# A change to a kernel

A Trainium2 kernel in Tile for eight cores. Each change is traced through the code before it is run; then its result is given, and at the end why.

## The inputs

From the reference program:

~~~python
kernel_name = 'mk_recurrent_d1_jaxref_r8_f9e0ab'
_drawn_inputs = setup_float32
def setup_float32(seed: int=0):
    np.random.seed(seed)
    _w = jnp.asarray
    def _L0_attn_setup():
        import jax, jax.numpy as jnp
        import numpy as np
        B, S, D, H = (2, 256, 128, 16)
        HD = D // H
        key = jax.random.key(0)
        ks = jax.random.split(key, 5)
        x = jax.random.normal(ks[0], (B, S, D), dtype=jnp.float32)
        qk_w = jax.random.normal(ks[1], (D, 2 * D), dtype=jnp.float32) * 0.02
        qk_b = jnp.zeros((2 * D,), dtype=jnp.float32)
        v_w = jax.random.normal(ks[2], (D, D), dtype=jnp.float32) * 0.02
        cproj_w = jax.random.normal(ks[3], (D, D), dtype=jnp.float32) * 0.02
        resid_gain = jnp.ones((1, H, 1, 1), dtype=jnp.float32)
        skip_gain = jnp.ones((1, H, 1, 1), dtype=jnp.float32)
        centre_gain = jnp.ones((1, H, 1, 1), dtype=jnp.float32)
        return {'x': x, 'qk_w': qk_w, 'qk_b': qk_b, 'v_w': v_w, 'cproj_w': cproj_w, 'resid_gain': resid_gain, 'skip_gain': skip_gain, 'centre_gain': centre_gain}
    _L0_attn_in = _L0_attn_setup()
    def _L0_ffn_setup():
        import jax, jax.numpy as jnp
        import numpy as np
        CAPACITY_FACTOR = 1.25
        key = jax.random.key(0)
        k1, k2, k3, k4 = jax.random.split(key, 4)
        B, S, D, E, H = (2, 256, 128, 16, 512)
        inputs = jax.random.normal(k1, (B, S, D), dtype=jnp.float32)
        gate_w = jax.random.normal(k2, (E, D), dtype=jnp.float32) / np.float32(np.sqrt(D))
        w1 = jax.random.normal(k3, (E, D, H), dtype=jnp.float32) / np.float32(np.sqrt(D))
        w2 = jax.random.normal(k4, (E, H, D), dtype=jnp.float32) / np.float32(np.sqrt(H))
        return {'inputs': inputs, 'gate_w': gate_w, 'w1': w1, 'w2': w2}
    _L0_ffn_in = _L0_ffn_setup()
    _d = {'L0_attn_x': _L0_attn_in['x'], 'L0_attn_qk_w': _L0_attn_in['qk_w'], 'L0_attn_qk_b': _L0_attn_in['qk_b'], 'L0_attn_v_w': _L0_attn_in['v_w'], 'L0_attn_cproj_w': _L0_attn_in['cproj_w'], 'L0_attn_resid_gain': _L0_attn_in['resid_gain'], 'L0_attn_skip_gain': _L0_attn_in['skip_gain'], 'L0_attn_centre_gain': _L0_attn_in['centre_gain'], 'L0_ffn_gate_w': _L0_ffn_in['gate_w'], 'L0_ffn_w1': _L0_ffn_in['w1'], 'L0_ffn_w2': _L0_ffn_in['w2']}
    _x0 = _d['L0_attn_x']
    _d['L0_attn_x'] = jax.random.normal(jax.random.fold_in(jax.random.key(0), 1), (4, 512, 128), dtype=_x0.dtype)
    del _x0
    return _d
def setup_float32(seed=0):
    import zlib
    import numpy as np
    out = dict(_drawn_inputs(seed))
    spreads = {'L0_attn_qk_b': (0.0, 0.8),
     'L0_attn_resid_gain': (1.0, 0.6),
     'L0_attn_skip_gain': (1.0, 0.6),
     'L0_attn_centre_gain': (1.0, 0.6)}
    factors = {'L0_attn_qk_w': 8.0,
     'L0_attn_v_w': 8.0,
     'L0_attn_cproj_w': 8.0,
     'L0_ffn_gate_w': 8.0,
     'L0_ffn_w1': 8.0,
     'L0_ffn_w2': 8.0}
    for name, (base, spread) in spreads.items():
        noise = np.random.default_rng([zlib.crc32(name.encode()), seed]).standard_normal(out[name].shape)
        drawn = base * np.exp(spread * noise) if base else spread * noise
        out[name] = jnp.asarray(drawn.astype(out[name].dtype))
    for name, factor in factors.items():
        out[name] = (out[name] * factor).astype(out[name].dtype)
    return out
def setup_inputs():
    return {k: jnp.asarray(v).astype(jnp.bfloat16) for k, v in setup_float32(0).items()}
~~~

## The kernel

This version passes the check below.

~~~python
import ml_dtypes
import numpy as np
import concourse.bass as bass
from concourse import mybir
AF = mybir.ActivationFunctionType
ALU = mybir.AluOpType
AX = mybir.AxisListType
BF = mybir.dt.bfloat16
FH = mybir.dt.float16
F32 = mybir.dt.float32
NPBF = ml_dtypes.bfloat16
SCALE = float(1.0 / np.sqrt(8.0))
NEG = -30000.0
CAP = 160
GROUPS = [list(range(8))]
def input_shard_spec():
    ex = ("core_a", "core_b", "hbm")
    return {
        "L0_attn_x": (("core_a", "core_b"), None, None),
        "L0_ffn_w1": (ex, None, None),
        "L0_ffn_w2": (ex, None, None),
    }
def _const_b2():
    linc = (np.arange(128)[:, None] <= np.arange(128)[None, :]).astype(float)
    onesu = np.tile((np.arange(32)[None, :] // 8 == np.arange(4)[:, None]).reshape(1, 128), (128, 1)).astype(float)
    row = np.arange(128)
    c8, e8 = row // 16, row % 16
    colf, ef = np.arange(256) // 16, np.arange(256) % 16
    tabs = []
    for ch in range(2):
        tabs.append(((ef[None, :] == e8[:, None]) & ((c8 + 8 * ch)[:, None] < colf[None, :])).astype(float))
    exph = np.zeros((128, 128))
    exph[:16] = (np.arange(128)[None, :] // 8 == np.arange(16)[:, None])
    ew = np.tile(16.0 - np.arange(16), (128, 1))
    return np.concatenate([onesu, linc, ew, exph, tabs[0], tabs[1]], axis=1).astype(NPBF)
def _const_f32():
    p = np.arange(128)
    um = np.stack([((p % 32) // 8 == u) for u in range(4)], 1).astype(np.float32)
    sl = np.zeros((128, 20), np.float32)
    for R in range(8):
        for e in range(2):
            sl[:, 2 * R + e] = 322 * R + 161 * e + 1 + p
    for j in range(4):
        R = 2 * j + p // 64
        e = (p % 64) // 32
        sl[:, 16 + j] = 322 * R + 161 * e + 129 + p % 32
    out = np.zeros((8, 128, 282), np.float32)
    j = np.arange(256)
    for R in range(8):
        out[R, :, 0:4] = um
        out[R, :, 4:24] = sl - 1288.0
        out[R, :, 24] = 2576.0 - 322 * R
        out[R, :, 25] = 322 * R - 1288.0
        out[R, :, 26:282] = 1.0 / (4 * (j // 2) + 2 * (R % 2) + j % 2 + 1.0)
    return out
def _const_half():
    out = np.zeros((2, 128, 64 + 256 + 64))
    k = np.arange(128)[:, None]
    c = np.arange(64)[None, :]
    for r in range(2):
        ok = k <= 4 * (c // 2) + 2 * r + c % 2
        out[r, :, 0:64] = np.where(ok, 0.0, NEG)
        out[r, :, 64:128] = ok
        out[r, :, 128:320] = 1.0
        for t in range(2):
            out[r, :, 320 + 32 * t:352 + 32 * t] = (k == 4 * np.arange(32)[None, :] + 2 * r + t)
    return out.astype(NPBF)
def _slot_row():
    s = np.arange(320)
    return np.tile(161 * (s // 160) + s % 160 + 1, (128, 1)).astype(np.float16)
def kernel(tc, ins, outs):
    nc = tc.nc
    V, S, G, T = nc.vector, nc.scalar, nc.gpsimd, nc.tensor
    ET = mybir.EngineType
    x, out = ins["L0_attn_x"], outs[0]
    tab_b2 = nc.inline_tensor(_const_b2(), name="tab_btwo")
    tab_f = nc.inline_tensor(_const_f32(), name="tab_f")
    tab_h = nc.inline_tensor(_const_half(), name="tab_h")
    tab_i = nc.inline_tensor(_slot_row(), name="tab_i")
    with (
        tc.sbuf_pool(name="sb", bufs=1) as sb,
        tc.sbuf_pool(name="pp", bufs=6) as pp,
        tc.psum_pool(name="psc", bufs=2) as psc,
        tc.psum_pool(name="pac", bufs=1) as pac,
        tc.psum_pool(name="pg", bufs=3) as pg,
        tc.manual_schedule(engines={ET.PE, ET.Activation, ET.DVE, ET.SP}),
    ):
        def gps(shape, dt=F32):
            return pg.tile(shape, dt, name="g", tag="g")
        def tt(name, shape, dt=F32):
            return sb.tile(shape, dt, name=name)
        xb = tt("xb", [128, 4, 128], BF)
        nc.sync.dma_start(out=xb[:], in_=x[0].rearrange("(j p) d -> p j d", p=128))
        gw = tt("gw", [16, 128], BF)
        nc.scalar.dma_start(out=gw[:], in_=ins["L0_ffn_gate_w"][:, :])
        qkw = tt("qkw", [128, 256], BF)
        nc.sync.dma_start(out=qkw[:], in_=ins["L0_attn_qk_w"][:, :])
        cc2 = tt("cc2", [128, 912], BF)
        nc.sync.dma_start(out=cc2[:, 0:400], in_=tab_b2[:, 0:400])
        qbr = tt("qbr", [1, 128], BF)
        nc.sync.dma_start(out=qbr[:], in_=ins["L0_attn_qk_b"][0:128].rearrange("(o f) -> o f", o=1))
        w1 = tt("w1", [128, 2, 512], BF)
        nc.sync.dma_start(out=w1[:], in_=ins["L0_ffn_w1"][:].rearrange("e d h -> d e h"))
        nc.sync.dma_start(out=cc2[:, 400:912], in_=tab_b2[:, 400:912])
        w2 = tt("w2", [128, 2, 4, 128], BF)
        nc.sync.dma_start(out=w2[:], in_=ins["L0_ffn_w2"][:].rearrange("e (p c) d -> p e c d", c=4))
        pid_sp = nc.sync.partition_id()
        cf = tt("cf", [128, 282])
        nc.sync.dma_start(out=cf[:], in_=tab_f[bass.ds(pid_sp, 1)].rearrange("o p f -> (o p) f"))
        ch = tt("ch", [128, 384], BF)
        nc.sync.dma_start(out=ch[:], in_=tab_h[bass.ds(pid_sp % 2, 1)].rearrange("o p f -> (o p) f"))
        vw = tt("vw", [128, 128], BF)
        nc.sync.dma_start(out=vw[:], in_=ins["L0_attn_v_w"][:, :])
        ci = tt("ci", [128, 320], FH)
        nc.sync.dma_start(out=ci[:], in_=tab_i[:, :])
        cp = tt("cp", [128, 128], BF)
        nc.sync.dma_start(out=cp[:], in_=ins["L0_attn_cproj_w"][:, :])
        gains = tt("gains", [16, 3], BF)
        with nc.allow_non_contiguous_dma(reason="16 gains"):
            for i, n in enumerate(["resid", "skip", "centre"]):
                nc.sync.dma_start(out=gains[:, i:i + 1], in_=ins[f"L0_attn_{n}_gain"][0, :, 0, :])
        xq = tt("xq", [128, 2, 128], BF)
        nc.sync.dma_start(
            out=xq[:],
            in_=x[0].rearrange("(m r t) d -> m r t d", r=2, t=2)[:, bass.ds(pid_sp % 2, 1), :, :].rearrange("m r t d -> m (r t) d"),
        )
        onesu, linc, ew = cc2[:, 0:128], cc2[:, 128:256], cc2[:, 256:272]
        exph = cc2[0:16, 272:400]
        ttab = [cc2[:, 400:656], cc2[:, 656:912]]
        maskneg, mu = ch[:, 0:64], ch[:, 64:320]
        sel = ch[:, 320:384]
        slid, crr2, cadd, rq = cf[:, 4:24], cf[:, 24:25], cf[:, 25:26], cf[:, 26:282]
        dum = tt("dum", [128, 512], BF)
        V.memset(dum[:], 0.0)
        warm = tt("warm", [128, 2], F32)
        V.memset(warm[:], 0.0)
        S.activation(warm[:, 1:2], warm[:, 0:1], AF.Exp)
        dps = psc.tile([128, 2, 512], F32, name="sc")
        def heat(n):
            for _ in range(n):
                T.matmul(dps[:, 0, :], lhsT=dum[:, 0:128], rhs=dum[:], start=True, stop=True, skip_group_check=True)
        onesb = tt("onesb", [128, 128], BF)
        V.memset(onesb[:], 1.0)
        identt = tt("identt", [128, 128], BF)
        G.affine_select(identt[:], onesb[:], pattern=[[-1, 128]], compare_op=ALU.is_equal, fill=0.0, base=0, channel_multiplier=1)
        ident = identt[:]
        pid_v = nc.vector.partition_id()
        r_v = pid_v % 2
        b_v = pid_v // 2
        vp = tt("vp", [128, 16, 160], BF)
        V.memset(vp[:], 0.0)
        heat(5)
        xt_ps = gps([128, 512], BF)
        for j in range(4):
            T.transpose(xt_ps[:, 128 * j:128 * j + 128], xb[:, j, :], ident)
        gwt_ps = gps([128, 16], BF)
        T.transpose(gwt_ps[:], gw[:], ident[0:16, 0:16])
        gwt = tt("gwt", [128, 16], BF)
        S.activation(gwt[:], gwt_ps[:], AF.Copy)
        xt = tt("xt", [128, 512], BF)
        S.activation(xt[:], xt_ps[:], AF.Copy)
        st = tt("st", [128, 4, 6])
        mv = tt("mv", [128, 4, 2])
        for j in range(4):
            V.bn_stats(st[:, j, :], xb[:, j, :])
        sg_ps = gps([128, 16])
        T.matmul(sg_ps[:], lhsT=onesb[:], rhs=gwt[:], start=True, stop=True)
        heat(1)
        lg = gps([128, 4, 16])
        for j in range(4):
            T.matmul(lg[:, j, :], lhsT=xt[:, 128 * j:128 * j + 128], rhs=gwt[:], start=True, stop=True)
        heat(6)
        for j in range(4):
            V.bn_aggr(mv[:, j, :], st[:, j, :])
        mus = tt("mus", [128, 4, 16])
        lgc, lmax, lz = tt("lgc", [128, 4, 16]), tt("lmax", [128, 4]), tt("lz", [128, 4, 16])
        eqw, val = tt("eqw", [128, 4, 16], BF), tt("val", [128, 4], BF)
        ve, rs, ya, yb, nmr = tt("ve", [128, 4]), tt("rs", [128, 4]), tt("ya", [128, 4]), tt("yb", [128, 4]), tt("nmr", [128, 4])
        V.tensor_scalar(ve[:], mv[:, :, 1], 1e-5, None, op0=ALU.add)
        V.tensor_scalar(rs[:].bitcast(mybir.dt.int32), ve[:].bitcast(mybir.dt.int32), -0.5, float(0x5F3759DF), op0=ALU.mult, op1=ALU.add)
        V.tensor_tensor(
            mus[:], sg_ps[:].unsqueeze(1).to_broadcast([128, 4, 16]), mv[:, :, 0:1].to_broadcast([128, 4, 16]), op=ALU.mult,
        )
        V.scalar_tensor_tensor(ya[:], rs[:], -0.5, rs[:], op0=ALU.mult, op1=ALU.mult)
        V.tensor_tensor(lgc[:], lg[:], mus[:], op=ALU.subtract)
        V.tensor_tensor(yb[:], ya[:], ve[:], op=ALU.mult)
        V.tensor_reduce(lmax[:], lgc[:], axis=AX.X, op=ALU.max)
        V.scalar_tensor_tensor(rs[:], yb[:], 1.5, rs[:], op0=ALU.add, op1=ALU.mult)
        V.tensor_tensor(lz[:], lgc[:], lmax[:].unsqueeze(2).to_broadcast([128, 4, 16]), op=ALU.subtract)
        V.scalar_tensor_tensor(eqw[:], lz[:], 0.0, ew.unsqueeze(1).to_broadcast([128, 4, 16]), op0=ALU.is_ge, op1=ALU.mult)
        V.scalar_tensor_tensor(ya[:], rs[:], -0.5, rs[:], op0=ALU.mult, op1=ALU.mult)
        V.tensor_reduce(val[:], eqw[:], axis=AX.X, op=ALU.max)
        V.tensor_tensor(yb[:], ya[:], ve[:], op=ALU.mult)
        V.scalar_tensor_tensor(rs[:], yb[:], 1.5, rs[:], op0=ALU.add, op1=ALU.mult)
        vall = tt("vall", [128, 8, 4], BF)
        with tc.collective(replica_groups=GROUPS, shared_outs=[vall[:]], sems=1, stream="a") as cc:
            inc = cc.remote_dma_broadcast_einops(vall[:], val[:], remote_sem=cc.sems[0], repeat="R p f -> S p R f")
            cc.wait_inc(cc.sems[0], inc, acquire=[vall[:]])
        V.scalar_tensor_tensor(nmr[:], mv[:, :, 0], -1.0, rs[:], op0=ALU.mult, op1=ALU.mult)
        xn = tt("xn", [128, 4, 128], BF)
        for j in range(3):
            V.tensor_scalar(xn[:, j, :], xb[:, j, :], mv[:, j, 0:1], rs[:, j:j + 1], op0=ALU.subtract, op1=ALU.mult)
        S.activation(xn[:, 3, :], xb[:, 3, :], AF.Identity, bias=nmr[:, 3:4], scale=rs[:, 3:4])
        qw4 = tt("qw4", [128, 4, 4, 32], BF)
        bq4 = tt("bq4", [1, 4, 4, 32], BF)
        um4 = onesu.rearrange("p (u c) -> p u c", u=4).unsqueeze(2)
        G.tensor_tensor(
            qw4[:], qkw[:, 0:128].rearrange("p (g c) -> p g c", g=4).unsqueeze(1).to_broadcast([128, 4, 4, 32]),
            um4.to_broadcast([128, 4, 4, 32]), op=ALU.mult,
        )
        G.tensor_tensor(
            bq4[:], qbr[:].rearrange("p (g c) -> p g c", g=4).unsqueeze(1).to_broadcast([1, 4, 4, 32]),
            um4[0:1].to_broadcast([1, 4, 4, 32]), op=ALU.mult,
        )
        mine = tt("mine", [128, 2, 128], BF)
        V.tensor_copy(mine[:], xn[:, bass.ds(r_v * 2, 2), :])
        xall = tt("xall", [128, 8, 256], BF)
        with tc.collective(replica_groups=GROUPS, shared_outs=[xall[:]], sems=1, stream="b") as cc:
            inc = cc.remote_dma_broadcast_einops(xall[:], mine[:].rearrange("p a b -> p (a b)"), remote_sem=cc.sems[0], repeat="R p f -> S p R f")
            cc.wait_inc(cc.sems[0], inc, acquire=[xall[:]])
        xnu_ps = gps([128, 512], BF)
        xnt_ps = gps([128, 512], BF)
        k_ps = gps([128, 128])
        qa_ps = psc.tile([128, 2, 512], F32, name="sc")[:, 0, :]
        qb_ps = pac.tile([128, 512], F32, name="acc")
        def qdst(u):
            return (qa_ps if u % 2 else qb_ps)[:, 256 * (u // 2):256 * (u // 2) + 256]
        for u in (0, 2, 1, 3):
            T.matmul(qdst(u), lhsT=bq4[:, u].rearrange("p g c -> p (g c)"), rhs=onesb[0:1, :].unsqueeze(1).to_broadcast([1, 2, 128]), start=(u < 2), stop=False, skip_group_check=True)
        T.transpose(xnt_ps[:, 0:128], xn[:, 0, :], ident)
        xnt = tt("xnt", [128, 512], BF)
        S.activation(xnt[:, 0:128], xnt_ps[:, 0:128], AF.Copy)
        for j in range(4):
            T.transpose(xnu_ps[:, 128 * j:128 * j + 128], xn[:, j, :], ident)
        T.matmul(k_ps[:], lhsT=qkw[:, 128:256], rhs=xnt[:, 0:128], start=True, stop=True)
        kt = tt("kt", [128, 512], BF)
        S.activation(kt[:, 0:128], k_ps[:], AF.Copy)
        m16 = tt("m16", [128, 16, 16], BF)
        V.tensor_tensor(
            m16[:].rearrange("p (b k) e -> p b k e", b=4),
            vall[:].rearrange("p (b r) k -> p b r k", r=2)[:, :, 0, :].unsqueeze(3).to_broadcast([128, 4, 4, 16]),
            ew.unsqueeze(1).unsqueeze(1).to_broadcast([128, 4, 4, 16]), op=ALU.is_equal,
        )
        m16f = m16[:].rearrange("p c e -> p (c e)")
        xqt = tt("xqt", [128, 128, 2], BF)
        V.tensor_copy(xqt[:], xnu_ps[:].rearrange("p (m r t) -> p m r t", r=2, t=2)[:, :, bass.ds(r_v, 1), :].rearrange("p m r t -> p m (r t)"))
        xqt2 = xqt[:].rearrange("p m t -> p (m t)")
        tot_ps = dps[:, 1, 0:2]
        for c in range(2):
            T.matmul(tot_ps[:, c:c + 1], lhsT=m16f[:, 128 * c:128 * c + 128], rhs=onesb[:, 0:1], start=True, stop=True)
        tots = tt("tots", [128, 2], BF)
        V.tensor_copy(tots[:], tot_ps)
        for u in (0, 2, 1, 3):
            T.matmul(qdst(u), lhsT=qw4[:, u].rearrange("p g c -> p (g c)"), rhs=xqt2, start=False, stop=True, skip_group_check=True)
        cnt = gps([128, 256])
        T.matmul(cnt[:], lhsT=linc, rhs=m16f, start=True, stop=False)
        for c in range(2):
            T.matmul(cnt[:], lhsT=tots[:, c:c + 1].to_broadcast([128, 128]), rhs=ttab[c], start=False, stop=(c == 1))
        for j in range(1, 4):
            T.transpose(xnt_ps[:, 128 * j:128 * j + 128], xn[:, j, :], ident)
        gbase = tt("gbase", [128, 16])
        V.tensor_scalar(
            gbase[:].rearrange("p (b k) -> p b k", b=4), vall[:].rearrange("p (b r) k -> p b r k", r=2)[:, :, 0, :],
            -161.0, crr2, op0=ALU.mult, op1=ALU.add,
        )
        qm = tt("qm", [128, 2, 2, 256], BF)
        V.tensor_copy(qm[:, :, 0, :], qb_ps[:].rearrange("p (v w) -> p v w", v=2))
        S.activation(qm[:, :, 1, :], qa_ps.rearrange("p (v w) -> p v w", v=2), AF.Copy)
        S.activation(xnt[:, 128:512], xnt_ps[:, 128:512], AF.Copy)
        prod = tt("prod", [128, 16, 16])
        V.tensor_tensor(prod[:], cnt[:].rearrange("p (c e) -> p c e", c=16), m16[:], op=ALU.mult)
        loc = tt("loc", [128, 16])
        V.tensor_reduce(loc[:], prod[:], axis=AX.X, op=ALU.add)
        gt, gsl = tt("gt", [128, 16]), tt("gsl", [128, 16])
        V.tensor_tensor(gt[:], loc[:], gbase[:], op=ALU.add)
        V.scalar_tensor_tensor(gsl[:], loc[:], CAP + 0.5, gt[:], op0=ALU.is_le, op1=ALU.mult)
        chunks = []
        for kb, us in ((0, 2), (1, 2), (2, 4), (3, 4)):
            for v in range(4 // us):
                for a in range(2):
                    chunks.append((a, kb, list(range(us * v, us * v + us))))
        live = {}
        qmu = qm[:].rearrange("p v w c -> p (v w) c")
        def scores(i):
            a, kb, us = chunks[i]
            n, w = len(us), 256 - 64 * kb
            sc = psc.tile([128, 2, 512], F32, name="sc")
            for gi in range(2):
                g = 2 * a + gi
                T.matmul(
                    sc[:, gi, 0:n * w], lhsT=kt[32 * g:32 * g + 32, 128 * kb:128 * kb + 128],
                    rhs=qmu[32 * g:32 * g + 32, us[0]:us[0] + n, 64 * kb:256], start=True, stop=False, skip_group_check=True,
                )
            for gi in range(2):
                T.matmul(
                    sc[:, gi, 0:n * w].rearrange("p (u w) -> p u w", u=n)[:, :, 0:64], lhsT=ident,
                    rhs=maskneg.unsqueeze(1).to_broadcast([128, n, 64]), start=False, stop=True, skip_group_check=True,
                )
            live[i] = sc
        def expo(i):
            a, kb, us = chunks[i]
            ncol = len(us) * (256 - 64 * kb)
            sc = live[i]
            pt = pp.tile([128, 2, 512], BF, name="pt")
            S.activation(pt[:, :, 0:ncol], sc[:, :, 0:ncol], AF.Exp, scale=SCALE)
            live[i] = pt
        vpf = vp[:].rearrange("p h c -> p (h c)")
        def pv(i):
            _, kb, us = chunks[2 * i]
            w = 256 - 64 * kb
            pts = [live.pop(2 * i), live.pop(2 * i + 1)]
            for n, u in enumerate(us):
                for kind in range(2):
                    for g in range(4):
                        o = (kb * 4 + g) * 160 + 32 * u
                        T.matmul(
                            acc[32 * g:32 * g + 32, 256 * kind + 64 * kb:256 * kind + 256],
                            lhsT=(vpf[:, o:o + 32] if kind == 0 else onesu[:, 32 * u:32 * u + 32]),
                            rhs=pts[g // 2][:, g % 2, n * w:n * w + w],
                            start=(kind == 0 and u == 0 and kb == 0), stop=(u == 3 and kb == 3), skip_group_check=True,
                        )
        oh = tt("oh", [128, 16, 320], BF)
        def hot(c):
            eng = G if c in (5, 10, 15) else V
            eng.tensor_scalar(oh[:, c, :], ci[:], gsl[:, c:c + 1], None, op0=ALU.is_equal)
        def disp(c):
            T.matmul(xd_ps[:], lhsT=xall[:, c // 2, 128 * (c % 2):128 * (c % 2) + 128], rhs=oh[:, c, :], start=(c == 0), stop=(c == 15))
        oht = tt("oht", [128, 20, 256], BF)
        def hott(c):
            eng = G if c in (3, 7, 11, 15, 19) else V
            eng.tensor_scalar(oht[:, c, :], gr[:], slid[:, c:c + 1], None, op0=ALU.is_equal)
        ht = tt("ht", [128, 2, 4, 160], BF)
        def ffn1(e, half, eng):
            h_ps = gps([128, 2, 160])
            for k in range(2):
                T.matmul(h_ps[:, k, :], lhsT=w1[:, e, 2 * half + k::4], rhs=xd[:, 160 * e:160 * e + 160], start=True, stop=True)
            dst = ht[:, e, 2 * half:2 * half + 2, :]
            if eng is V:
                V.tensor_scalar(dst, h_ps[:], 0.0, None, op0=ALU.max)
            else:
                S.activation(dst, h_ps[:], AF.Relu)
        scores(0)
        expo(0)
        scores(1)
        k2_ps = pac.tile([128, 512], F32, name="acc")
        T.matmul(k2_ps[:, 0:384], lhsT=qkw[:, 128:256], rhs=xnt[:, 128:512], start=True, stop=True)
        S.activation(kt[:, 128:512], k2_ps[:, 0:384], AF.Copy)
        v_ps = gps([128, 512])
        for j in range(4):
            T.matmul(v_ps[:, 128 * j:128 * j + 128], lhsT=xnt[:, 128 * j:128 * j + 128], rhs=vw[:], start=True, stop=True)
        for c in range(16):
            hot(c)
        gso = tt("gso", [128, 4], FH)
        V.tensor_scalar(gso[:], gsl[:].rearrange("p (b k) -> p b k", b=4)[:, bass.ds(b_v, 1), :].rearrange("p b k -> p (b k)"), cadd, None, op0=ALU.add)
        V.tensor_tensor(lz[:], lz[:], rs[:].unsqueeze(2).to_broadcast([128, 4, 16]), op=ALU.mult)
        xd_ps = gps([128, 320])
        expo(1)
        S.activation(
            vp[:].rearrange("p h (u c) -> p h u c", u=4)[:, :, :, 0:8],
            v_ps[:].rearrange("p (h u e) -> p h u e", u=4, e=8), AF.Copy,
        )
        vn = tt("vn", [128, 4, 16, 8], BF)
        G.tensor_copy(vn[:].rearrange("p j (g u) e -> p (j g) u e", u=4), vp[:].rearrange("p h (u c) -> p h u c", u=4)[:, :, :, 0:8])
        acc = pac.tile([128, 512], F32, name="acc")
        scores(2)
        for c in range(0, 4):
            disp(c)
        expo(2)
        scores(3)
        for c in range(4, 9):
            disp(c)
        expo(3)
        for c in range(9, 12):
            disp(c)
        scores(4)
        for c in range(12, 16):
            disp(c)
        gr_ps = gps([128, 2, 128])
        for kb in range(4):
            T.matmul(
                gr_ps[:, :, 32 * kb:32 * kb + 32], lhsT=gso[:, kb:kb + 1].to_broadcast([128, 128]),
                rhs=sel.rearrange("p (t m) -> p t m", t=2), start=(kb == 0), stop=True, skip_group_check=True,
            )
        expo(4)
        le = tt("le", [128, 4, 16])
        S.activation(le[:], lz[:], AF.Exp)
        gr = tt("gr", [128, 256], FH)
        xd = tt("xd", [128, 320], BF)
        V.tensor_copy(xd[:], xd_ps[:])
        V.tensor_copy(gr[:], gr_ps[:].rearrange("p t m -> p (t m)"))
        pv(0)
        scores(5)
        for c in (3, 7, 11, 15, 19):
            hott(c)
        ffn1(0, 0, V)
        ffn1(0, 1, S)
        expo(5)
        scores(6)
        ffn1(1, 0, V)
        ffn1(1, 1, V)
        eo = tt("eo", [128, 384], BF)
        eos = [tt("eoa", [128, 8, 128], BF), tt("eob", [128, 8, 128], BF), tt("eoc", [64, 8, 128], BF)]
        expo(6)
        with tc.collective(replica_groups=GROUPS, shared_outs=[e[:] for e in eos], sems=3, stream="c") as cc:
            for e in range(2):
                eo_ps = gps([128, 128])
                for c in range(4):
                    T.matmul(eo_ps[:], lhsT=ht[:, e, c, 0:128], rhs=w2[:, e, c, :], start=(c == 0), stop=(c == 3))
                V.tensor_copy(eo[:, 128 * e:128 * e + 128], eo_ps[:])
                cc.remote_dma_broadcast_einops(eos[e][:], eo[:, 128 * e:128 * e + 128], remote_sem=cc.sems[e], repeat="R p f -> S p R f")
                if e == 0:
                    scores(7)
            et_ps = gps([64, 128])
            for c in range(4):
                for e in range(2):
                    T.matmul(et_ps[32 * e:32 * e + 32, :], lhsT=ht[:, e, c, 128:160], rhs=w2[:, e, c, :], start=(c == 0), stop=(c == 3), skip_group_check=True)
            V.tensor_copy(eo[0:64, 256:384], et_ps[:])
            cc.remote_dma_broadcast_einops(eos[2][:], eo[0:64, 256:384], remote_sem=cc.sems[2], repeat="R p f -> S p R f")
            for e in range(3):
                cc.wait_inc(cc.sems[e], 16, acquire=[eos[e][:]])
        expo(7)
        pv(1)
        hott(0)
        hott(1)
        hott(2)
        hott(4)
        psum_ = tt("psum_", [128, 4])
        V.tensor_reduce(psum_[:], le[:], axis=AX.X, op=ALU.add)
        pn = tt("pn", [128, 4])
        hott(5)
        V.reciprocal(pn[:], psum_[:])
        p2 = tt("p2", [128, 4, 2], BF)
        hott(6)
        V.tensor_copy(p2[:, :, 0], pn[:])
        hott(8)
        V.tensor_tensor(p2[:, :, 1], pn[:], p2[:, :, 0], op=ALU.subtract)
        scores(8)
        expo(8)
        pv(2)
        scores(9)
        pq_ps = gps([128, 2, 2])
        for t in range(2):
            for kb in range(4):
                T.matmul(pq_ps[32 * kb:32 * kb + 32, t, :], lhsT=sel[:, 32 * t:32 * t + 32], rhs=p2[:, kb, :], start=True, stop=True)
        gn_ps = gps([128, 3])
        T.matmul(gn_ps[:], lhsT=exph, rhs=gains[:], start=True, stop=True)
        for c in (9, 10):
            hott(c)
        ph = tt("ph", [128, 2])
        V.tensor_reduce(ph[:], pq_ps[:], axis=AX.X, op=ALU.add)
        gn = tt("gn", [128, 3])
        V.tensor_copy(gn[:], gn_ps[:])
        V.tensor_scalar(ph[:], ph[:], 0.5, None, op0=ALU.mult)
        cprg = tt("cprg", [128, 128], BF)
        V.tensor_scalar(cprg[:], cp[:], gn[:, 0:1], None, op0=ALU.mult)
        expo(9)
        uv_ps = gps([128, 256])
        for kb in range(4):
            T.matmul(
                uv_ps[:, 64 * kb:256], lhsT=vn[:, kb].rearrange("p h e -> p (h e)"),
                rhs=mu[:, 0:256 - 64 * kb], start=(kb == 0), stop=(kb == 3), skip_group_check=True,
            )
        vq_ps = gps([128, 256])
        T.matmul(vq_ps[:], lhsT=vw[:], rhs=xqt2, start=True, stop=True)
        scores(10)
        pv(3)
        uv = tt("uv", [128, 256])
        V.scalar_tensor_tensor(uv[:], uv_ps[:], gn[:, 2:3], rq, op0=ALU.mult, op1=ALU.mult)
        for c in (12, 13):
            hott(c)
        bs = tt("bs", [128, 128, 2], BF)
        V.scalar_tensor_tensor(bs[:].rearrange("p m t -> p (m t)"), vq_ps[:], gn[:, 1:2], uv[:], op0=ALU.mult, op1=ALU.subtract)
        for c in (14, 16, 17, 18):
            hott(c)
        expo(10)
        rsum = tt("rsum", [128, 256])
        at = tt("at", [128, 128, 2], BF)
        atf = at[:].rearrange("p m t -> p (m t)")
        def normal(lo, hi):
            V.reciprocal(rsum[:, lo:hi], acc[:, 256 + lo:256 + hi])
            V.tensor_tensor(atf[:, lo:hi], acc[:, lo:hi], rsum[:, lo:hi], op=ALU.mult)
        normal(0, 128)
        gq_ps = gps([128, 2, 128])
        et = tt("et", [128, 4, 128], BF)
        def comb(c):
            rhs = eos[c % 2][:, c // 2, :] if c < 16 else et[:, c - 16, :]
            for t in range(2):
                T.matmul(gq_ps[:, t, :], lhsT=oht[:, c, 128 * t:128 * t + 128], rhs=rhs, start=(c == 0 and t == 0), stop=(c == 19), skip_group_check=True)
        scores(11)
        expo(11)
        for c in range(0, 16, 2):
            comb(c)
        pv(4)
        for c in range(1, 16, 2):
            comb(c)
        ev = eos[2][:].rearrange("p (j r) f -> p j r f", r=2)
        V.tensor_copy(et[0:64, :, :], ev[:, :, 0, :])
        V.tensor_copy(et[64:128, :, :], ev[:, :, 1, :])
        normal(128, 192)
        for c in range(16, 20):
            comb(c)
        s_ps = gps([128, 2, 128])
        for t in range(2):
            T.matmul(s_ps[:, t, :], lhsT=bs[:, :, t], rhs=cp[:], start=(t == 0), stop=False, skip_group_check=True)
        pv(5)
        normal(192, 256)
        th = tt("th", [128, 2, 128])
        wg = tt("wg", [128, 2, 128])
        for t in range(2):
            S.activation(th[:, t, :], gq_ps[:, t, :], AF.Tanh, scale=ph[:, t:t + 1])
        V.scalar_tensor_tensor(wg[:], th[:], 1.0, gq_ps[:], op0=ALU.add, op1=ALU.mult)
        y = tt("y", [128, 2, 128])
        fin = tt("fin", [128, 256], BF)
        for t in range(2):
            T.matmul(s_ps[:, t, :], lhsT=at[:, :, t], rhs=cprg[:], start=False, stop=True, skip_group_check=True)
        for t in range(2):
            V.scalar_tensor_tensor(y[:, t, :], s_ps[:, t, :], ph[:, t:t + 1], wg[:, t, :], op0=ALU.mult, op1=ALU.mult)
        V.tensor_tensor(fin[:], y[:].rearrange("p a b -> p (a b)"), xq[:].rearrange("p a b -> p (a b)"), op=ALU.add)
        fall = sb.tile([128, 8, 256], BF, name="fall")
        with tc.collective(replica_groups=GROUPS, shared_outs=[fall[:]], sems=2, stream="d") as cc:
            for h in range(2):
                hs = slice(64 * h, 64 * h + 64)
                cc.remote_dma_broadcast_einops(fall[hs], fin[hs], remote_sem=cc.sems[h], repeat="R p f -> S p R f")
            for h in range(2):
                hs = slice(64 * h, 64 * h + 64)
                cc.wait_inc(cc.sems[h], 16, acquire=[fall[hs]])
                (nc.sync if h == 0 else nc.scalar).dma_start(
                    out=out[:].rearrange("b (m r t) d -> m b r (t d)", r=2, t=2)[hs],
                    in_=fall[hs].rearrange("p (b r) f -> p b r f", r=2),
                )
~~~

## The check

Each version is built for the chip and then run in the instruction-level simulator with its race detector on. The run must end, and the outputs must be finite and agree with the reference within bounds. A version can fail by a data race, a semaphore race, a deadlock, NaN or inf, wrong values, a read of memory that it has not written, or a refusal by the build. The simulator fills memory that was never written with NaN and refuses most reads of bytes that still belong to an earlier tile. Tile gives a tile its slot at its first write; tiles of one tag take their slots in the order in which the code first writes them, while other ready work may be reordered; a deadlock over slots is found when the kernel is built.

## Change 1, to the kernel above

~~~diff
--- before.py
+++ after.py
@@ -11,7 +11,9 @@
 NPBF = ml_dtypes.bfloat16
 SCALE = float(1.0 / np.sqrt(8.0))
 NEG = -30000.0
+FAR = -1e30
 CAP = 160
+BOUND = 70.0
 GROUPS = [list(range(8))]
 def input_shard_spec():
     ex = ("core_a", "core_b", "hbm")
@@ -32,7 +34,8 @@
     exph = np.zeros((128, 128))
     exph[:16] = (np.arange(128)[None, :] // 8 == np.arange(16)[:, None])
     ew = np.tile(16.0 - np.arange(16), (128, 1))
-    return np.concatenate([onesu, linc, ew, exph, tabs[0], tabs[1]], axis=1).astype(NPBF)
+    hind = (np.arange(128)[:, None] // 8 == np.arange(32)[None, :]).astype(float)
+    return np.concatenate([onesu, linc, ew, exph, tabs[0], tabs[1], hind], axis=1).astype(NPBF)
 def _const_f32():
     p = np.arange(128)
     um = np.stack([((p % 32) // 8 == u) for u in range(4)], 1).astype(np.float32)
@@ -95,13 +98,13 @@
         nc.scalar.dma_start(out=gw[:], in_=ins["L0_ffn_gate_w"][:, :])
         qkw = tt("qkw", [128, 256], BF)
         nc.sync.dma_start(out=qkw[:], in_=ins["L0_attn_qk_w"][:, :])
-        cc2 = tt("cc2", [128, 912], BF)
+        cc2 = tt("cc2", [128, 944], BF)
         nc.sync.dma_start(out=cc2[:, 0:400], in_=tab_b2[:, 0:400])
         qbr = tt("qbr", [1, 128], BF)
         nc.sync.dma_start(out=qbr[:], in_=ins["L0_attn_qk_b"][0:128].rearrange("(o f) -> o f", o=1))
         w1 = tt("w1", [128, 2, 512], BF)
         nc.sync.dma_start(out=w1[:], in_=ins["L0_ffn_w1"][:].rearrange("e d h -> d e h"))
-        nc.sync.dma_start(out=cc2[:, 400:912], in_=tab_b2[:, 400:912])
+        nc.sync.dma_start(out=cc2[:, 400:944], in_=tab_b2[:, 400:944])
         w2 = tt("w2", [128, 2, 4, 128], BF)
         nc.sync.dma_start(out=w2[:], in_=ins["L0_ffn_w2"][:].rearrange("e (p c) d -> p e c d", c=4))
         pid_sp = nc.sync.partition_id()
@@ -126,6 +129,7 @@
         )
         onesu, linc, ew = cc2[:, 0:128], cc2[:, 128:256], cc2[:, 256:272]
         exph = cc2[0:16, 272:400]
+        hind = cc2[:, 912:944]
         ttab = [cc2[:, 400:656], cc2[:, 656:912]]
         maskneg, mu = ch[:, 0:64], ch[:, 64:320]
         sel = ch[:, 320:384]
@@ -420,6 +424,10 @@
                 cc.wait_inc(cc.sems[e], 16, acquire=[eos[e][:]])
         expo(7)
         pv(1)
+        qsq = tt("qsq", [128, 4, 256], BF)
+        ksq = tt("ksq", [128, 512], BF)
+        G.tensor_tensor(qsq[:], qmu, qmu, op=ALU.mult)
+        G.tensor_tensor(ksq[:], kt[:], kt[:], op=ALU.mult)
         hott(0)
         hott(1)
         hott(2)
@@ -454,6 +462,21 @@
         cprg = tt("cprg", [128, 128], BF)
         V.tensor_scalar(cprg[:], cp[:], gn[:, 0:1], None, op0=ALU.mult)
         expo(9)
+        sq_ps = gps([64, 512])
+        for h in range(2):
+            for u in range(2):
+                T.matmul(sq_ps[0:32, 256 * h:256 * h + 256], lhsT=hind, rhs=qsq[:, 2 * h + u, :], start=(u == 0), stop=(u == 1), skip_group_check=True)
+        T.matmul(sq_ps[32:64, :], lhsT=hind, rhs=ksq[:], start=True, stop=True, skip_group_check=True)
+        sqm = tt("sqm", [64, 1], BF)
+        V.tensor_reduce(sqm[:], sq_ps[:], axis=AX.X, op=ALU.max)
+        sqt_ps = gps([1, 64], BF)
+        T.transpose(sqt_ps[:], sqm[:], ident[0:64, 0:64])
+        sqr, sqp = tt("sqr", [1, 64]), tt("sqp", [1, 32])
+        V.tensor_copy(sqr[:], sqt_ps[:])
+        V.tensor_tensor(sqp[:], sqr[:, 0:32], sqr[:, 32:64], op=ALU.mult)
+        sqx, safe = tt("sqx", [1, 1]), tt("safe", [1, 1], mybir.dt.int32)
+        V.tensor_reduce(sqx[:], sqp[:], axis=AX.X, op=ALU.max)
+        V.tensor_scalar(safe[:], sqx[:], BOUND * BOUND / (SCALE * SCALE), None, op0=ALU.is_le)
         uv_ps = gps([128, 256])
         for kb in range(4):
             T.matmul(
@@ -480,6 +503,39 @@
             V.reciprocal(rsum[:, lo:hi], acc[:, 256 + lo:256 + hi])
             V.tensor_tensor(atf[:, lo:hi], acc[:, lo:hi], rsum[:, lo:hi], op=ALU.mult)
         normal(0, 128)
+        def exact_attention():
+            fm = sb.tile([128, 2, 128], BF, name="fm")
+            V.memset(fm[:], 0.0)
+            V.memset(fm[:, 1, 0:64], FAR)
+            V.tensor_scalar(fm[:, 0, 0:64], maskneg, FAR / NEG, None, op0=ALU.mult)
+            V.tensor_scalar(fm[:, 1, 64:128], maskneg, FAR / NEG, None, op0=ALU.mult)
+            nm, sm = sb.tile([128, 32], F32, name="nm"), sb.tile([128, 32], F32, name="sm")
+            for Q in range(2):
+                nkb = 2 * Q + 2
+                for u in range(4):
+                    for g in range(4):
+                        i = 16 * Q + 4 * u + g
+                        fs = psc.tile([128, 2, 512], F32, name="sc")
+                        T.matmul(fs[:, 0, 0:128 * nkb], lhsT=qmu[32 * g:32 * g + 32, u, 128 * Q:128 * Q + 128], rhs=kt[32 * g:32 * g + 32, 0:128 * nkb], start=True, stop=False, skip_group_check=True)
+                        for d in range(2):
+                            T.matmul(fs[:, 0, 256 * Q + 128 * d:256 * Q + 128 * d + 128], lhsT=fm[:, d, :], rhs=ident, start=False, stop=True, skip_group_check=True)
+                        V.tensor_reduce(nm[:, i:i + 1], fs[:, 0, 0:128 * nkb], axis=AX.X, op=ALU.max)
+                        V.tensor_scalar(nm[:, i:i + 1], nm[:, i:i + 1], -SCALE, None, op0=ALU.mult)
+                        pf = pp.tile([128, 2, 512], BF, name="pt")
+                        S.activation(pf[:, 0, 0:128 * nkb], fs[:, 0, 0:128 * nkb], AF.Exp, scale=SCALE, bias=nm[:, i:i + 1], accum_out=sm[:, i:i + 1])
+                        V.reciprocal(sm[:, i:i + 1], sm[:, i:i + 1])
+                        V.tensor_scalar(pf[:, 0, 0:128 * nkb], pf[:, 0, 0:128 * nkb], sm[:, i:i + 1], None, op0=ALU.mult)
+                        ft = fs[:, 1, 0:256].bitcast(BF)
+                        for kb in range(nkb):
+                            T.transpose(ft[:, 128 * kb:128 * kb + 128], pf[:, 0, 128 * kb:128 * kb + 128], ident)
+                        V.tensor_copy(pf[:, 1, 0:128 * nkb], ft[:, 0:128 * nkb])
+                        for kb in range(nkb):
+                            o = (kb * 4 + g) * 160 + 32 * u
+                            T.matmul(
+                                acc[32 * g:32 * g + 32, 128 * Q:128 * Q + 128], lhsT=vpf[:, o:o + 32], rhs=pf[:, 1, 128 * kb:128 * kb + 128],
+                                start=(Q == 0 and u == 0 and kb == 0), stop=(u == 3 and kb == nkb - 1), skip_group_check=True,
+                            )
+            V.tensor_copy(atf, acc[:, 0:256])
         gq_ps = gps([128, 2, 128])
         et = tt("et", [128, 4, 128], BF)
         def comb(c):
@@ -504,6 +560,9 @@
             T.matmul(s_ps[:, t, :], lhsT=bs[:, :, t], rhs=cp[:], start=(t == 0), stop=False, skip_group_check=True)
         pv(5)
         normal(192, 256)
+        is_safe = nc.values_load(safe[0:1, 0:1], engines=(ET.PE, ET.Activation, ET.DVE), min_val=0, max_val=1)
+        with tc.If(is_safe == 0):
+            exact_attention()
         th = tt("th", [128, 2, 128])
         wg = tt("wg", [128, 2, 128])
         for t in range(2):
~~~

### Trace

1. Hunks in order.
- Constants `FAR`, `BOUND`.
- `_const_b2` gains `hind`, 32 columns.
- `cc2` becomes [128, 944], with its second DMA covering 400:944.
- Name `hind = cc2[:, 912:944]`.
- After `pv(1)`: Pool writes `qsq` [128,4,256] and `ksq` [128,512].
- After `expo(9)`: two tiles of tag `g` (`sq_ps`, `sqt_ps`), and small tiles `sqm`, `sqr`, `sqp`, `sqx`, `safe`.
- `exact_attention()`: tags `sc` and `pt`, tiles `fm`, `nm`, `sm`, rewrites of `acc` and `atf`.
- Before `th`: `values_load` on three engines, then `tc.If(is_safe == 0)`.

2. Constant table. Widths are 128+128+16+128+256+256 = 912, plus 32 = 944. `tab_b2[:, 400:944]` fills `cc2[:, 400:944]`, so `hind` is written before use. The two `ttab` slices end at 912 and are unmoved. Column h of `hind` is one on rows 8h..8h+7; columns 16..31 are all zero because the largest p//8 is 15. Closed.

3. Pool squares. `qmu` views `qm` as (v w): `qm[:, v, 0]` comes from `qb_ps`, u = 2v, and `qm[:, v, 1]` from `qa_ps`, u = 2v+1, so the index is u. Operands are `qm`, `kt`, `qsq`, `ksq`, all SBUF bf16, legal for Pool. `kt[:, 0:128]` and `kt[:, 128:512]` were written by the two Copy activations. Does a Pool instruction read another core's preceding Pool output? No: both read ScalarE and VectorE results on their own partitions, and the consumer of the squares is PE, which Tile makes wait. No later writer of `qm` or `kt` exists.

4. Norm matmuls. For h=0 the group u=0,1 fills `sq_ps[0:32, 0:256]`; h=1 uses qsq 2,3 into columns 256:512. Each operand is [128,32] by [128,256]. Row i then holds the head's squared norm in one half and zeros in the other, since `qw4` masks features by u. The maximum over 512 columns is therefore right.
Does the second `start=True` damage the first half? The Trainium skill's PSUM page says the flag clears bits over the bank and quadrants, not data, and loses sums only for a group still open. The h=0 group has already closed, so its data stays. Rows 32:64 are another quadrant and one matmul. All 64x512 are written; 2048 bytes is one bank.

5. The reduction. `sqm` [64,1] bf16 is a maximum, not a sum, so no low-precision accumulation occurs; `val` has the same form. The transpose takes [64,1] with a 64x64 identity into [1,64] bf16, matching its input dtype. The count 64 is even, unit step, so the pairs of 2-byte slots are aligned. `sqr` reads it on VectorE, legal from PSUM. `sqp` multiplies columns 0:32 by 32:64, both from partition 0, so no quadrant mismatch. `safe` gets 0 or 1 in int32 from an fp32 compare with 4900·8 = 39200.

6. Slots of tag `g`, three of them. Order near the change: `et_ps`, `pq_ps`, `gn_ps`, `sq_ps`, `sqt_ps`, `uv_ps`, `vq_ps`, `gq_ps`, `s_ps`.
`sq_ps` needs `et_ps` gone: its reader, the copy to `eo`, is earlier on VectorE. `sqt_ps` needs `pq_ps` gone: the reduce into `ph` precedes `sqm`. `uv_ps` needs `gn_ps` gone: the `gn` copy precedes `cprg`. `vq_ps` needs the `sqm` reduce. `gq_ps` needs the `sqr` copy; `s_ps` needs the `uv` operation.
Can PE and VectorE wait on each other? PE's transpose waits for `sqm`, which waits for the `sq_ps` matmuls earlier on PE. VectorE then waits in `sqr` for that transpose, and everything between on VectorE needs no later PE work. PE's wait for `qsq` goes to Pool, whose earlier `hott` calls need only `gr` and `cf`. No cycle.

7. Which branch runs? Layer-normed inputs with weights of scale 0.16 give q and k entries of deviation near 1.8, with a bias of 0.8 on q. Squared norms over 8 features average near 30, and their maxima lie perhaps near 100 to 150. The product of maxima is probably 10000 to 20000, below 39200. The branch is probably skipped, but it is traced too, because the build sees it and a core could take it.

8. Branch, mask. The product with `ident` gives out[m,n] = fm[n,m]: m is a query, n a key. For Q=0, d=0, queries 0:64 get the diagonal mask on key block 0 and 64:128 get zero. For d=1, queries 0:64 get `FAR` on key block 1 and 64:128 the diagonal. For Q=1 the same holds at columns 256 and 384, blocks 2 and 3, with blocks 0 and 1 free. -1e30 is finite in bf16 and times zero stays zero, so no NaN arises. Every row keeps key 0, so the maximum is finite and the sum is at least near 1.

9. Branch, buffers. `fs` is two banks: scores in half 0 (at most 512 columns) and `ft`, 256 fp32 words or 512 bf16, in half 1. Each is written before its read. There are 32 iterations over two `sc` slots and six `pt` slots; each tile's accessors lie within its own iteration. Before the branch, `expo(11)` frees the last `sc` tile and `pv(5)` the last `pt` tiles. `gq_ps` and `s_ps` are untouched.

10. Branch, `acc`. For each g the start flag is on at Q=0, u=0, kb=0 only, clearing that quadrant's bits. The second kb and u=1..3 accumulate in columns 0:128; Q=1's first write at 128:256 finds clear bits and overwrites, then adds. The last trip is Q=1, u=3, g=3, kb=3, o = (12+3)·160+96 = 2496, ending at 2528, inside 2560. `normal(192, 256)` has read `acc` earlier; Tile tracks that write after read. Probabilities are already divided by `sm`, so `atf` is a plain copy.

11. Conditional and engines. The body uses PE, ScalarE and VectorE, exactly the `engines` tuple; no Pool, SP, DMA or collective lies inside. The value comes from `safe` in SBUF, written by VectorE before. Could `at` be unwritten when the branch is skipped? `normal` wrote 0:128, 128:192 and 192:256 unconditionally. The `s_ps` accumulation stays open across the branch, but nothing in the branch touches its bank. How the builder forms `is_safe == 0` is not printed; nothing shown refuses it.

12. Space. Additions per partition are about 2 KiB for `qsq`, 1 KiB for `ksq`, 0.5 KiB for `fm` and small tiles. The growth is small. PSUM stays at 4+1+3 = 8 banks.

13. Forecast: no fault found. The riskiest new access is the conditional rewrite of `acc` and `atf`. It closes on `normal(192, 256)` standing before the `If`, so both paths leave `atf` written, and on the body using only engines that hold the value. The remaining risk is a builder objection to the conditional under manual scheduling. The version should pass.

Verdict before the run: it passes the check (chance of passing: 75 in 100).

### Result

The version passed the check.

## Why change 1 passed

A near version deadlocked:

~~~text
concourse.bass_interp.DeadlockException: Deadlock detected!
Tile g_787 (needed by I-769, BassTileConditionalBlock from kernel.py::564) is waiting for a slot of tag 'g' (without tag= or offset=, a tile's tag is its name) of pool 'pg' (bufs=3); only 2 of that tag's slots are held (by g_635, g_720), but this control-flow block can't start until as many are free as its body uses.
If the tiles on a line above must be live at the same time, raise bufs= for their tag or give some of them another tag.
Core 0, ins I-1356, InstActivation from kernel.py::569 deadlocked waiting for instruction I-769, BassTileConditionalBlock from kernel.py::564 to start in instruction I-1356
[cut]
~~~

From that version to this one:

~~~diff
--- before.py
+++ after.py
@@ -526,5 +526,5 @@
                         V.reciprocal(sm[:, i:i + 1], sm[:, i:i + 1])
                         V.tensor_scalar(pf[:, 0, 0:128 * nkb], pf[:, 0, 0:128 * nkb], sm[:, i:i + 1], None, op0=ALU.mult)
-                        ft = gps([128, 512], BF)
+                        ft = fs[:, 1, 0:256].bitcast(BF)
                         for kb in range(nkb):
                             T.transpose(ft[:, 128 * kb:128 * kb + 128], pf[:, 0, 128 * kb:128 * kb + 128], ident)
~~~

The place most likely to break was the slot supply of the new `tc.If` block, not its arithmetic. The message states the rule: a control-flow block "can't start until as many are free as its body uses".

At the `If`, two of tag `g`'s three slots are held (`g_635`, `g_720`). These are likely `gq_ps` and `s_ps`: both are written before the block and read or accumulated after it, in the `AF.Tanh` activations and the `at`/`cprg` matmuls. The near version asked for more `g` tiles in its body with `ft = gps([128, 512], BF)`. One slot was free. The block waited for slots that only code after it could release, and `I-1356`, likely a tanh activation, waited for the block `I-769`.

Here `ft = fs[:, 1, 0:256].bitcast(BF)` puts the transposes in the second bank of the `sc` tile: 256 fp32 words give 512 bf16 columns, the four blocks that `nkb` reaches at most. Apart from `fm`, `nm` and `sm`, whose tags no code outside uses, the body then draws only on `sc` and `pt`, whose outside tiles end before the block: the last `sc` reader is `expo(11)`, the last `pt` reader `pv(5)`. `acc` is an already held tile, rewritten rather than allocated.

On a chip. No chip run of this version is shown, and a pass in the simulator leaves that open.

The trace in hindsight. The forecast was right. Step 9 decided it: `ft` sits inside `fs`, `expo(11)` and `pv(5)` free the `sc` and `pt` slots, and `gq_ps` and `s_ps` are untouched. It did not state that the whole block needs its slots free at the start, and step 13 named the `acc` and `atf` rewrite as the riskiest access instead.

Step 12 is false: "0.5 KiB for `fm` and small tiles". `fm` alone is 512 bytes; `nm`, `sm`, `sqm`, `sqr`, `sqp`, `sqx` and `safe` add 650 before padding, 1162 in all.

Step 7 rests on estimated norms; which branch ran is not shown. Step 11 left the builder's handling of `is_safe == 0` open; the pass settles that it builds.

To carry over. When a conditional block is inserted between the writes and the later reads of pooled tiles, count per tag the slots still held across it and check that its body draws only on tags with enough free slots.
